# A change to a kernel

A Trainium2 kernel in raw Bass. Each change is traced through the code before it is run; then its result is given, and at the end why.

## The inputs

The reference program's inputs, by name, type and shape:

~~~text
x: float32 [32, 64, 256]
ctx_2048: float32 [32, 64, 256]
mask_1xSxS2_ff0: float32 [1, 64, 64]
L0_attn_Wq: float32 [256, 256]
L0_attn_Wk: float32 [256, 128]
L0_attn_Wv: float32 [256, 128]
L0_attn_Wo: float32 [256, 256]
L0_attn_lam_q1: float32 [8]
L0_attn_lam_k1: float32 [8]
L0_attn_lam_q2: float32 [8]
L0_attn_lam_k2: float32 [8]
L0_attn_g: float32 [16]
L0_xattn_W: float32 [64, 64]
L0_ffn_select_weight: float32 [8, 256, 8]
L0_ffn_select_mean_diff: float32 [8, 256]
L0_ffn_imp_center: float32 [8]
L0_ffn_imp_slope: float32 [8]
L0_ffn_lora_update: float32 [8, 256, 8]
L0_ffn_lora_degen: float32 [8, 256, 8]
L0_ffn_bias_w: float32 [8, 256]
L0_ffn_debias_w: float32 [8, 256]
L1_attn_A_log: float32 [32]
L1_attn_D: float32 [32]
L1_attn_B_w: float32 [64, 256]
L1_attn_B_b: float32 [64]
L1_attn_C_w: float32 [64, 256]
L1_attn_C_b: float32 [64]
L1_attn_dt_w: float32 [32, 256]
L1_attn_dt_b: float32 [32]
L1_attn_out_w: float32 [256, 256]
L1_attn_out_b: float32 [256]
L1_xattn_Wq: float32 [256, 2048]
L1_xattn_bq: float32 [2048]
L1_xattn_Wk: float32 [256, 512]
L1_xattn_bk: float32 [512]
L1_xattn_Wv: float32 [256, 512]
L1_xattn_bv: float32 [512]
L1_xattn_Wo: float32 [2048, 256]
L1_xattn_qn_w: float32 [128]
L1_xattn_kn_w: float32 [128]
L1_ffn_Wg: float32 [8, 256, 256]
L1_ffn_Wu: float32 [8, 256, 256]
L1_ffn_Wd: float32 [8, 256, 256]
L1_ffn_Ga: float32 [2, 256, 64]
L1_ffn_Gb: float32 [2, 64, 256]
L1_ffn_Ua: float32 [2, 256, 64]
L1_ffn_Ub: float32 [2, 64, 256]
L1_ffn_Da: float32 [2, 256, 64]
L1_ffn_Db: float32 [2, 64, 256]
L1_ffn_Wr: float32 [256, 8]
L1_ffn_temperature: float32 [1]
~~~

## The kernel

This version passes the check below. Parts that the changes do not touch are left out, as marked.

~~~python
import math
from contextlib import ExitStack
import numpy as np
import concourse.bass as bass
from concourse import mybir
F32 = mybir.dt.float32
F32R = mybir.dt.float32r
BF16 = mybir.dt.bfloat16
ALU = mybir.AluOpType
ACT = mybir.ActivationFunctionType
AX = mybir.AxisListType
P = 128
BATCH, SEQ, E = 32, 64, 256
TILES = BATCH * SEQ // P
# ... lines 15 to 22 left out
        self.nc, self.ctx, self.dram = nc, ctx, dram
        self.psum = ctx.enter_context(nc.psum_tensor("psum", [P, 8, 512], F32))
# ... lines 25 to 28 left out
    def sb(self, name, shape, dtype=F32):
        return self.ctx.enter_context(self.nc.sbuf_tensor(name, shape, dtype))
    def sem(self, name):
        self.semaphores.append(self.nc.alloc_semaphore(name=name))
        return self.semaphores[-1]
# ... lines 34 to 44 left out
        sb = lambda name, shape: scope.enter_context(nc.sbuf_tensor(f"{stage}_{name}", shape, F32))
        self.core = core
        self.sum2, self.half = sb("sum2", [P, TILES]), sb("half", [P, TILES])
# ... lines 48 to 76 left out
class FirstRows:
    PARTS = 4
    def __init__(self, core):
        self.core = core
# ... lines 81 to 87 left out
        core = self.core
# ... lines 89 to 92 left out
        core = self.core
# ... lines 94 to 98 left out
D_HEADS, D_KV_HEADS, D_HD = 16, 8, 8
# ... lines 100 to 102 left out
def differential_attention(core):
    nc, dram, ps, ident = core.nc, core.dram, core.psum, core.ident
    with ExitStack() as scope:
        sb = lambda name, shape, dt=F32: scope.enter_context(nc.sbuf_tensor(f"da_{name}", shape, dt))
        sem = lambda name: core.sem(f"da_{name}")
# ... lines 108 to 123 left out
        values = sb("values", [P, 2, D_KV_HEADS, 64])
# ... lines 125 to 133 left out
        loaded = sem("loaded")
        consts_set, lam_ready, lam_dots, lam_exps, wo_scaled, lam_steps = (
            sem(n) for n in ("consts_set", "lam_ready", "lam_dots", "lam_exps", "wo_scaled", "lam_steps"))
# ... lines 137 to 146 left out
        def pipeline(eng, turn):
            first, last = 1, TILES - 3
# ... lines 149 to 154 left out
        def started(t, first):
            return not isinstance(t, int) or t >= first
# ... lines 157 to 243 left out
        def _(dve):
# ... lines 245 to 251 left out
            heads = ps[:, 6:8, :].rearrange("p r (g c) -> p r g c", c=64)
            sums = [heads[:, r, :, 0:34].rearrange("p g (h d) -> p g h d", d=17)[:, :, :, D_DV] for r in range(2)]
            weighted = [heads[:, r, :, 0:34].rearrange("p g (h d) -> p g h d", d=17)[:, :, :, 0:D_DV] for r in range(2)]
            pair = lambda a: a.rearrange("p (g h) -> p g h", h=2)
# ... lines 256 to 437 left out
C_HEADS, C_HD = 8, 8
PARTS = 3
STACK = PARTS * C_HD
# ... lines 441 to 443 left out
RING = 4
V_COLS = 32
SELU_SCALE, SELU_ALPHA = 1.0507009873554805, 1.6732632423543772
def feature_attention(core):
    nc, dram, ps, ident = core.nc, core.dram, core.psum, core.ident
    with ExitStack() as scope:
        sb = lambda name, shape, dt=F32: scope.enter_context(nc.sbuf_tensor(f"fa_{name}", shape, dt))
        sem = lambda name: core.sem(f"fa_{name}")
# ... lines 452 to 461 left out
        values = sb("values", [P, RING, 2, 2 * C_HEADS, V_COLS])
# ... lines 463 to 473 left out
        loaded, ones_loaded, consts_set, cleared_values, scaled_rstd = (sem(n) for n in ("loaded", "ones_loaded", "consts_set", "cleared_values", "scaled_rstd"))
# ... lines 475 to 487 left out
        def pipeline(eng, turn):
            first, last = 1, TILES - 3
# ... lines 490 to 498 left out
        def started(t, first):
            return not isinstance(t, int) or t >= first
        @block.sync
        def _(sp):
# ... lines 503 to 508 left out
            def load(t, slot, round):
# ... lines 510 to 513 left out
                of = dram["q_parts"][:, groups, :].rearrange("r g f -> r (g f)")
                sp.dma_start(q_stack[0:PARTS * STACK, slot].rearrange("p b h f -> p (b h f)"),
                             of[:, None].to_broadcast([STACK, PARTS, 2 * C_HEADS * E])).then_inc(stacked[slot], 16)
                first = dram["k_parts"][0:STACK, groups, :].rearrange("r g f -> r (g f)")
                row = first.ap[0][0]
                of = bass.AP(first.tensor, first.offset, [[row, STACK], [C_HD * row, PARTS], [1, 2 * C_HEADS * E]])
# ... lines 520 to 702 left out
        def _(pe):
# ... lines 704 to 725 left out
            def mix(tile, slot, b, half):
                pe.wait_ge(exp_done, 8 * tile + (4 * b + 2 * half + 2))
                if half == 0:
                    if b or started(tile, 1):
                        pe.wait_ge(mixed_ready, 2 * tile + b)
                    pe.wait_ge(values_ready, tile + 1)
                for k in range(2):
                    for c in range(4):
                        h = 4 * half + c
                        done = nc.tensor.matmul(ps[32 * c:32 * c + 32, 6, half * E:(half + 1) * E], values[:, slot, k, 8 * b + h, :],
                                                probs[:, h // 2, h % 2, k, :], start=(k == 0), stop=(k == 1), skip_group_check=True)
                done.then_inc(mixed_done, 1)
# ... lines 738 to 750 left out
            def turn(t, ring, rounds, valid):
                def heads(b, g):
# ... lines 753 to 806 left out
F_N, F_S, F_H = 8, 8, 8
# ... lines 808 to 812 left out
def selected_update(core):
    nc, dram, ps, ident = core.nc, core.dram, core.psum, core.ident
    with ExitStack() as scope:
        sb = lambda name, shape, dt=F32: scope.enter_context(nc.sbuf_tensor(f"ff_{name}", shape, dt))
        sem = lambda name: core.sem(f"ff_{name}")
# ... lines 818 to 821 left out
        center, slope, first = sb("center", [P, F_N]), sb("slope", [P, F_N]), sb("first", [P, F_N])
# ... lines 823 to 827 left out
        raw, dist, gate, hot = (sb(name, [P, TILES, F_N]) for name in ("raw", "dist", "gate", "hot"))
# ... lines 829 to 832 left out
        loaded, zeroed, shift_step, shift_psum, shift_ready = (sem(n) for n in ("loaded", "zeroed", "shift_step", "shift_psum", "shift_ready"))
# ... lines 834 to 839 left out
        def pipeline(eng, turn, before):
            first, last = 2, TILES - before
# ... lines 842 to 850 left out
        def started(t, first):
            return not isinstance(t, int) or t >= first
# ... lines 853 to 1014 left out
LEVELS = SEQ.bit_length() - 1
S_GROUP = 4
S_GROUPS = TILES // S_GROUP
def state_space(core, staged):
    nc, dram, ps, ident = core.nc, core.dram, core.psum, core.ident
    with ExitStack() as scope:
        sb = lambda name, shape, dt=F32: scope.enter_context(nc.sbuf_tensor(f"ss_{name}", shape, dt))
        sem = lambda name: core.sem(f"ss_{name}")
# ... lines 1023 to 1041 left out
        weights_loaded, loaded, next_weights = (sem(n) for n in ("weights_loaded", "loaded", "next_weights"))
# ... lines 1043 to 1052 left out
        XT_BANK, SCORES_BANK, DT_BANK, SPANS_BANK = 0, 3, 4, 6
# ... lines 1054 to 1057 left out
        def pipeline(eng, turn, before):
            first = 3
# ... lines 1060 to 1068 left out
        def started(t, first):
            return not isinstance(t, int) or t >= first
# ... lines 1071 to 1107 left out
        def _(act):
            act.preload_act_table_set(EXP_LN)
            ln.on_scalar(act)
            def keep_xT(g):
# ... lines 1112 to 1114 left out
                for c in range(KC):
                    nc.scalar.copy(xT[:, g % 2, c], ps[:, XT_BANK + c, :]).then_inc(xT_ready, 1)
            def biased_bc(g):
# ... lines 1118 to 1120 left out
                nc.scalar.activation(bc[:, g % 2], ps[:, bc_bank(g), :], ACT.Identity, bias=bias_bc[:]).then_inc(bc_ready, 1)
            def softplus_tail(g):
# ... lines 1123 to 1125 left out
                nc.scalar.activation(dt_tail[:, of_group(g)], dt_tail[:, of_group(g)], ACT.Ln, bias=1.0).then_inc(tail_log, 1)
            def keep_scores(g):
                act.wait_ge(scored, g + 1)
                nc.scalar.copy(scoresT[:, of_group(g)].rearrange("p t q -> p (t q)"), ps[:, SCORES_BANK, :]).then_inc(scores_ready, 1)
# ... lines 1130 to 1142 left out
            act.wait_ge(loaded, LOADS)
# ... lines 1144 to 1159 left out
            def turn(t, place, valid):
                if valid(t):
                    act.wait_ge(y_psum, t + 1)
                    nc.scalar.copy(yT[:, place(0)], ps[:, 6, 0:E]).then_inc(yT_ready, 1)
            pipeline(act, turn, 2)
        @block.vector
        def _(dve):
# ... lines 1167 to 1189 left out
            def own_terms(g):
                dve.wait_ge(scores_ready, g + 1)
                nc.vector.tensor_tensor(same[:], scoresT[:, of_group(g)], ident[:, None, :].to_broadcast([P, S_GROUP, P]), ALU.mult).then_inc(own_step, 1)
# ... lines 1193 to 1200 left out
            def decayed_steps(g):
                dve.wait_ge(decay_ready, 2 * g + 2)
                nc.vector.tensor_tensor(decay_dt[:, of_group(g)], decay[:, of_group(g)],
                                        dt[:, of_group(g), None, :].to_broadcast([P, S_GROUP, LEVELS, S_HEADS]), ALU.mult).then_inc(decay_dt_ready, 1)
# ... lines 1205 to 1216 left out
            dve.wait_ge(loaded, LOADS)
# ... lines 1218 to 1235 left out
            def turn(t, place, valid):
                if valid(t):
# ... lines 1238 to 1240 left out
                    nc.vector.tensor_tensor(outputs[:].rearrange("p m (h d) -> p m h d", d=S_HD),
                                            ps[:, 3 * place(0):3 * place(0) + 3, :].rearrange("p k (m h d) -> p (k m) h d", m=2, d=S_HD),
                                            decay[:, t, :, :, None].to_broadcast([P, LEVELS, S_HEADS, S_HD]), ALU.mult).then_inc(outputs_ready, 1)
# ... lines 1244 to 1257 left out
        def _(pe):
# ... lines 1259 to 1288 left out
            def span(g):
# ... lines 1290 to 1292 left out
                for m in range(LEVELS):
                    k, at = SPANS_BANK + m // (LEVELS // 2), m % (LEVELS // 2)
# ... lines 1295 to 1302 left out
            pe.wait_ge(loaded, LOADS)
# ... lines 1304 to 1314 left out
            def turn(t, place, valid):
# ... lines 1316 to 1337 left out
                if valid(t):
                    pe.wait_ge(own_ready, t + 1)
                    pe.wait_ge(sums_ready, t + 1)
                    if isinstance(t, int) and t == 0:
                        pe.wait_ge(decay_ready, 2 * S_GROUPS)
                    for c in range(KC):
                        columns = slice(c * P, (c + 1) * P)
                        y = ps[:, 6, columns]
                        nc.tensor.matmul(y, own_rows[:, place(0), columns], ident[:], start=True, stop=False)
                        for m in range(LEVELS // 2):
                            done = nc.tensor.matmul(y, sums[:, place(0), m, columns], ident[:], start=False, stop=(m == LEVELS // 2 - 1))
                    done.then_inc(y_psum, 1)
            pipeline(pe, turn, 2)
G_HEADS, G_KV, G_HD = 16, 4, 128
G_GROUP = G_HEADS // G_KV
Q_COLS, KV_COLS = G_HEADS * G_HD, G_KV * G_HD
G_CHUNK = Q_COLS // G_KV
def three_passes(nc, out, lhsT, rhs, start, stop):
    for k, (i, j) in enumerate(((0, 0), (1, 0), (0, 1))):
        done = nc.tensor.matmul(out, lhsT[i], rhs[j], start=start and k == 0, stop=stop and k == 2)
    return done
def grouped_attention(core, raw):
    nc, dram, ps, ident = core.nc, core.dram, core.psum, core.ident
    with ExitStack() as scope:
        sb = lambda name, shape, dt=F32: scope.enter_context(nc.sbuf_tensor(f"ga_{name}", shape, dt))
        sem = lambda name: core.sem(f"ga_{name}")
        ln = RowNorm(core, "ga", scope)
        w_q_high, w_q_low = sb("w_q_high", [P, KC, Q_COLS], F32R), sb("w_q_low", [P, KC, Q_COLS], F32R)
# ... lines 1366 to 1372 stand in the diff
        xn, ctxT_k, ctxT_v = sb("xn", [P, E]), sb("ctxT_k", [P, KC, P]), sb("ctxT_v", [P, KC, P])
        ctxT_high, ctxT_low = sb("ctxT_high", [P, KC, P], F32R), sb("ctxT_low", [P, KC, P], F32R)
        xT_high, xT_low = sb("xT_high", [P, E], F32R), sb("xT_low", [P, E], F32R)
        q, q_scaled = sb("q", [P, Q_COLS]), sb("q_scaled", [P, Q_COLS])
        q_sum, q_log, q_inv = sb("q_sum", [P, G_HEADS]), sb("q_log", [P, G_HEADS]), sb("q_inv", [P, G_HEADS])
# ... lines 1378 to 1392 stand in the diff
        q_psum, q_ready, squares_ready, q_sums, q_logs, q_invs, q_scaled_ready, qT_psum, qT_ready = (
# ... lines 1394 to 1407 stand in the diff
            for t in range(-2, first):
                turn(t, lambda k: 0 <= k < TILES)
            with eng.Fori(first, last) as t:
                turn(t, lambda k: True)
            for t in range(last, TILES + 1):
                turn(t, lambda k: 0 <= k < TILES)
        def started(t, first):
            return not isinstance(t, int) or t >= first
        @block.sync
        def _(sp):
# ... lines 1418 to 1424 stand in the diff
            def turn(t, valid):
                if valid(t + 1):
                    if started(t, 0):
                        sp.wait_ge(k_psum, t + 1)
                    sp.dma_start(ctxT_k[:], ctx_rows[:, :, bass.ts(t + 1, P)]).then_inc(ctx_k_ready, 16)
                if valid(t):
                    if started(t, 1):
                        sp.wait_ge(v_psum, t)
                    sp.dma_start(ctxT_v[:], ctx_rows[:, :, bass.ts(t, P)]).then_inc(ctx_v_ready, 16)
                if isinstance(t, int) and t == -1:
                    sp.wait_ge(w_q_split, KC + 1)
                    sp.dma_start(raw[:].rearrange("p (h e) -> p h e", e=E), chunked(dram["ga_w_o"])).then_inc(w_o_loaded, 16)
            pipeline(sp, turn)
            sp.wait_ge(ctx_v_ready, 16 * TILES)
# ... lines 1439 to 1448 stand in the diff
                    columns = slice(HALF * G_HD * half, HALF * G_HD * (half + 1))
                    pool.wait_ge(q_invs, 2 * t + (half + 3))
                    nc.gpsimd.tensor_tensor(q_scaled[:, columns].rearrange("p (h d) -> p h d", d=G_HD), q[:, columns].rearrange("p (h d) -> p h d", d=G_HD),
                                            q_inv[:, heads, None].to_broadcast([P, HALF, G_HD]), ALU.mult).then_inc(q_scaled_ready, 1)
                if valid(t):
                    pool.wait_ge(ctx_highs, t + 1)
                    nc.gpsimd.tensor_tensor(ctxT_low[:], ctxT_v[:], ctxT_high[:].bitcast(F32), ALU.subtract).then_inc(ctx_lows, 1)
                if valid(t + 1):
                    scale_queries(0)
                    pool.wait_ge(k_highs, t + 2)
                    nc.gpsimd.tensor_tensor(k_low[:], k_squares[:], k_high[:].bitcast(F32), ALU.subtract).then_inc(k_lows, 1)
                    scale_queries(1)
                if isinstance(t, int) and t == -2:
                    pool.wait_ge(w_q_highs, 2)
                    nc.gpsimd.tensor_tensor(w_q_low[:, 1, Q_COLS // 2:], raw[:, KC * Q_COLS - Q_COLS // 2:],
                                            w_q_high[:, 1, Q_COLS // 2:].bitcast(F32), ALU.subtract).then_inc(w_q_split, 1)
                if isinstance(t, int) and t == -1:
# ... lines 1466 to 1472 stand in the diff
            act.preload_act_table_set(EXP_LN)
            ln.on_scalar(act)
            act.wait_ge(w_q_highs, 1)
            nc.scalar.copy(w_q_high[:, 1], raw[:, Q_COLS:]).then_inc(w_q_highs, 1)
# ... lines 1477 to 1479 left out
            def query_rms(n, half):
                heads = slice(HALF * half, HALF * (half + 1))
                act.wait_ge(q_sums, 2 * n + (half + 1))
                nc.scalar.activation(q_log[:, heads], q_sum[:, heads], ACT.Ln, bias=rms_eps[:], scale=1.0 / G_HD).then_inc(q_logs, 1)
                act.wait_ge(q_logs, 2 * n + (half + 1))
# ... lines 1485 to 1497 stand in the diff
                    act.wait_ge(ctx_v_ready, 16 * t + 16)
                    nc.scalar.copy(ctxT_high[:], ctxT_v[:]).then_inc(ctx_highs, 1)
# ... lines 1500 to 1516 left out
                if valid(t + 1):
                    act.wait_ge(k_psum, t + 2)
                    for j in range(G_KV):
                        done = nc.scalar.activation(k_raw[:, j * P:(j + 1) * P], ps[:, 2, j * P:(j + 1) * P], ACT.Identity, bias=bias_k[:, j:j + 1])
# ... lines 1521 to 1524 left out
                    nc.scalar.copy(k_high[:], k_squares[:]).then_inc(k_highs, 1)
                    query_rms(t + 1, 1)
                    act.wait_ge(k_sums, t + 2)
                    nc.scalar.activation(k_log[:], ps[:, 2, :], ACT.Ln, bias=rms_eps[:], scale=1.0 / G_HD).then_inc(k_logs, 1)
                    act.wait_ge(k_logs, t + 2)
                    nc.scalar.activation(k_inv[:], k_log[:], ACT.Exp, scale=-0.5).then_inc(k_invs, 1)
                if valid(t):
                    act.wait_ge(probsT_psum, t + 1)
                    nc.scalar.copy(probsT_high[:].rearrange("p (b c) -> p b c", b=2), ps[:, 4:6, :]).then_inc(probsT_highs, 1)
                def take_queries(g):
                    act.wait_ge(qT_psum, 4 * t + (g + 5))
                    nc.scalar.copy(qT[:, 4 * g:4 * g + 4].rearrange("p h t -> p (h t)"), ps[:, g % 2, :]).then_inc(qT_ready, 1)
# ... lines 1537 to 1539 left out
                if valid(t + 2):
                    act.wait_ge(xT_psum, t + 3)
                    nc.scalar.copy(xT_high[:], ps[:, 2, 0:E]).then_inc(xT_highs, 1)
                if valid(t + 1):
                    take_queries(2)
                    take_queries(3)
# ... lines 1546 to 1556 stand in the diff
            ln.on_vector(dve)
            nc.vector.memset(ones[:].bitcast(F32), 1.0)
            nc.vector.memset(rms_eps[:], RMS_EPS).then_inc(consts_set, 1)
# ... lines 1560 to 1566 stand in the diff
            def biased(n, g):
                dve.wait_ge(q_psum, 4 * n + (g + 1))
                nc.vector.tensor_tensor(q[:, g * G_CHUNK:(g + 1) * G_CHUNK], ps[:, g % 2, :], bias_q[:, g * G_CHUNK:(g + 1) * G_CHUNK],
                                        ALU.add).then_inc(q_ready, 1)
            def query_sums(n, half):
                columns = slice(HALF * G_HD * half, HALF * G_HD * (half + 1))
                dve.wait_ge(squares_ready, 4 * n + (2 * half + 2))
                nc.vector.tensor_reduce(q_sum[:, HALF * half:HALF * (half + 1)], q_scaled[:, columns].rearrange("p (h d) -> p h d", d=G_HD),
# ... lines 1575 to 1583 stand in the diff
                                        ALU.subtract).then_inc(w_q_split, 1)
            def gains():
                dve.wait_ge(loaded, LOADS)
                nc.vector.scalar_tensor_tensor(gain[:], gain_q[:], float(np.float32(1.0) / np.sqrt(np.float32(G_HD))), gain_k[:],
                                               ALU.mult, ALU.mult).then_inc(consts_set, 1)
                dve.wait_ge(consts_set, 2)
            def turn(t, valid):
                if isinstance(t, int) and t == -1:
# ... lines 1592 to 1601 stand in the diff
                if valid(t + 2):
                    ln.normalise(xn[:], t + 2).then_inc(xn_ready, 1)
                if valid(t):
                    if isinstance(t, int) and t == 0:
                        dve.wait_ge(w_v_split, 1)
                    dve.wait_ge(turned, t + 1)
                    nc.vector.tensor_tensor(probs[:], ps[:, 6:8, :].rearrange("p k (h s) -> p (k h) s", s=SEQ),
# ... lines 1609 to 1619 stand in the diff
                    query_sums(t + 1, 0)
                if isinstance(t, int) and t == -1:
                    dve.wait_ge(w_o_loaded, 16)
                    nc.vector.tensor_copy(w_o_high[:], raw[:].rearrange("p (h e) -> p h e", e=E)).then_inc(w_o_highs, 1)
# ... lines 1624 to 1628 left out
                if valid(t - 1):
                    mixed_low(t - 1, 2)
                    mixed_low(t - 1, 3)
# ... lines 1632 to 1645 left out
                if valid(t):
                    dve.wait_ge(probsT_highs, t + 1)
                    nc.vector.tensor_tensor(probsT_low[:].rearrange("p (b c) -> p b c", b=2), ps[:, 4:6, :],
                                            probsT_high[:].rearrange("p (b c) -> p b c", b=2).bitcast(F32), ALU.subtract).then_inc(probsT_lows, 1)
                if valid(t + 2):
                    dve.wait_ge(xT_highs, t + 3)
# ... lines 1652 to 1662 stand in the diff
        def _(pe):
            def query(n, g):
                if g >= 2:
                    pe.wait_ge(q_ready, 4 * n + (g - 1))
                for c in range(KC):
                    rows, columns = slice(c * P, (c + 1) * P), slice(g * G_CHUNK, (g + 1) * G_CHUNK)
# ... lines 1669 to 1682 stand in the diff
                    if started(t, 1):
                        pe.wait_ge(probsT_lows, t)
                    for j in range(G_KV):
                        pe.wait_ge(qT_ready, 4 * t + (j + 1))
                        for b in range(2):
                            half = slice(SEQ * b, SEQ * b + SEQ)
                            done = nc.tensor.matmul(ps[half, 4 + j // 2, (j % 2) * E:(j % 2 + 1) * E], kT[:, j * P + SEQ * b:j * P + SEQ * b + SEQ],
                                                    qT[:, 4 * j:4 * j + 4, SEQ * b:SEQ * b + SEQ], start=True, stop=True)
                    done.then_inc(scored, 1)
                if valid(t + 1):
                    if isinstance(t, int) and t == -1:
# ... lines 1694 to 1697 left out
                if valid(t):
                    pe.wait_ge(scoresT_ready, t + 1)
                    if started(t, 1):
                        pe.wait_ge(x_ready, t)
# ... lines 1702 to 1717 stand in the diff
                        pe.wait_ge(loaded, LOADS)
                        pe.wait_ge(consts_set, 2)
                    pe.wait_ge(ctx_k_ready, 16 * t + 32)
                    for j in range(G_KV):
                        for c in range(KC):
                            done = nc.tensor.matmul(ps[:, 2, j * P:(j + 1) * P], w_k[:, c, j * P:(j + 1) * P], ctxT_k[:, c],
# ... lines 1724 to 1734 stand in the diff
                            for weight in (w_o_high, w_o_low):
                                nc.tensor.matmul(ps[:, 6, 0:E], mixedT_high[:, h], weight[:, h], start=(h == 0 and weight is w_o_high), stop=False)
                    for j in range(G_KV):
                        pe.wait_ge(mixed_lows, 4 * t + (j - 3))
                        for h in range(4 * j, 4 * j + 4):
                            done = nc.tensor.matmul(ps[:, 6, 0:E], mixedT_low[:, h], w_o_high[:, h], start=False, stop=(h == G_HEADS - 1))
                    done.then_inc(out_psum, 1)
                if valid(t):
                    pe.wait_ge(probs_ready, t + 1)
                    if started(t, 1):
                        pe.wait_ge(mixed_lows, 4 * t)
                    for j in range(G_HEADS // 2):
# ... lines 1747 to 1753 left out
                def turn_queries(g):
# ... lines 1755 to 1759 left out
                    for h in range(4 * g, 4 * g + 4):
                        done = nc.tensor.transpose(ps[:, g % 2, (h % 4) * P:(h % 4 + 1) * P], q_scaled[:, h * G_HD:(h + 1) * G_HD], ident[:])
# ... lines 1762 to 1771 left out
                    done.then_inc(xT_psum, 1)
                if valid(t):
                    if isinstance(t, int) and t == 0:
# ... lines 1775 to 1781 stand in the diff
                    done.then_inc(v_psum, 1)
                if valid(t + 1):
                    turn_queries(2)
                    turn_queries(3)
            pipeline(pe, turn)
M_EXPERTS, M_FF = 8, 256
# ... lines 1788 to 1792 left out
def mixture(core):
    nc, dram, ps, ident = core.nc, core.dram, core.psum, core.ident
    with ExitStack() as scope:
        sb = lambda name, shape, dt=F32: scope.enter_context(nc.sbuf_tensor(f"mo_{name}", shape, dt))
        sem = lambda name: core.sem(f"mo_{name}")
        ln = RowNorm(core, "mo", scope)
        RAW, RING, LAG, MATRICES = 2, 2, 2, 3
# ... lines 1800 to 1802 left out
        raw = sb("raw", [P, RAW, MATRICES, KC, M_FF])
        w_high, w_low = (sb(name, [P, RING, MATRICES, KC, M_FF], F32R) for name in ("w_high", "w_low"))
        w_route = sb("w_route", [P, KC, M_EXPERTS])
        temperature, first = sb("temperature", [P, 1]), sb("first", [P, M_EXPERTS])
# ... lines 1807 to 1817 left out
        loaded, lora_loaded, xn_ready, xT_psum, xT_ready, xT_highs, xT_lows, routed, logits_ready, route_step, inverted = (
            sem(n) for n in ("loaded", "lora_loaded", "xn_ready", "xT_psum", "xT_ready", "xT_highs", "xT_lows", "routed",
# ... lines 1820 to 1835 left out
        def _(sp):
            def load_expert(e):
# ... lines 1838 to 1841 left out
                for k, name in enumerate(("gate", "up", "down")):
                    sp.dma_start(raw[:, e % RAW, k], chunked(dram[f"mo_w_{name}"][M_ORDER[e]])).then_inc(raw_loaded[e % RAW], 16)
            load_expert(0)
            for out, src in ((w_route[:], chunked(dram["mo_w_route"])), (temperature[:], dram["mo_temperature"].to_broadcast([P, 1])),
                             (first[:], dram["ff_first"])):
                sp.dma_start(out, src).then_inc(loaded, 16)
# ... lines 1848 to 1857 left out
        def _(pool):
            def x_low(p):
                pool.wait_ge(xT_highs, p + 1)
                pool.wait_ge(xT_ready, p + 1)
                nc.gpsimd.tensor_tensor(xT_low[:, p], xT[:, p % 4], xT_high[:, p].bitcast(F32), ALU.subtract).then_inc(xT_lows, 1)
            def add_lora(e):
                x = M_ORDER[e]
                for k in range(MATRICES):
                    pool.wait_ge(raw_loaded[e % RAW], EXPERT_LOADS * (e // RAW + 1))
                    pool.wait_ge(fold_kept, MATRICES * x + (k + 1))
                    nc.gpsimd.tensor_tensor(raw[:, e % RAW, k], raw[:, e % RAW, k], lora[:, x, k], ALU.add).then_inc(folded, 1)
            def weights_low(e):
                for k in range(MATRICES):
                    pool.wait_ge(w_highs, MATRICES * e + (k + 1))
                    nc.gpsimd.tensor_tensor(w_low[:, e % RING, k], raw[:, e % RAW, k], w_high[:, e % RING, k].bitcast(F32),
                                            ALU.subtract).then_inc(w_lows, 1)
# ... lines 1874 to 1880 left out
        def _(act):
            act.preload_act_table_set(EXP_LN)
            ln.on_scalar(act)
            def keep_xT(p):
# ... lines 1885 to 1888 left out
                nc.scalar.copy(xT[:, p % 4].rearrange("p c t -> p (c t)"), ps[:, TURN_BANK + p % 2, :]).then_inc(xT_ready, 1)
            def weight_high(e, k):
# ... lines 1891 to 1896 left out
                nc.scalar.copy(w_high[:, e % RING, k], raw[:, e % RAW, k]).then_inc(w_highs, 1)
            def keep_fold(j):
                act.wait_ge(folded_psum, j + 1)
                nc.scalar.copy(lora[:, j // MATRICES, j % MATRICES].rearrange("p c f -> p (c f)"), ps[:, TURN_BANK + j % 2, :]).then_inc(fold_kept, 1)
            def hold(s):
                act.wait_ge(down_psum, s + 1)
                nc.scalar.copy(held[:, s], ps[:, HELD_BANK, :]).then_inc(held_ready, 1)
            def middle_high(j):
                act.wait_ge(mid_ready, j + 1)
                nc.scalar.copy(mid_high[:, j // FT % 4, j % FT], mid[:, j % 4]).then_inc(mid_highs, 1)
# ... lines 1907 to 1912 left out
            for s in range(STEPS):
# ... lines 1914 to 1923 left out
                if s == 3:
                    act.wait_ge(routed, PAIRS)
                    nc.scalar.copy(logits[:], ps[:, LOGITS_BANK, 0:TILES * M_EXPERTS].rearrange("p (t e) -> p t e", t=TILES)).then_inc(logits_ready, 1)
# ... lines 1927 to 1944 left out
        def _(dve):
# ... lines 1946 to 1956 left out
            def first_low(k):
                dve.wait_ge(w_highs, k + 1)
                nc.vector.tensor_tensor(w_low[:, 0, k], raw[:, 0, k], w_high[:, 0, k].bitcast(F32), ALU.subtract).then_inc(first_lows, 1)
            def route(part):
                if part == 0:
                    dve.wait_ge(loaded, 3 * 16)
# ... lines 1963 to 1968 left out
                if part == 1:
# ... lines 1970 to 1974 left out
                    nc.vector.tensor_scalar(dist[:], gate[:], ZONE_CENTER, None, ALU.subtract).then_inc(route_step, 1)
# ... lines 1976 to 1980 left out
                if part == 2:
# ... lines 1982 to 1994 left out
                    nc.vector.tensor_tensor(rank[:], rank[:], every(first), ALU.mult).then_inc(route_step, 1)
                    dve.wait_ge(route_step, 12)
                    nc.vector.tensor_reduce(best[:], rank[:], AX.X, ALU.max).then_inc(route_step, 1)
                if part == 3:
# ... lines 1999 to 2007 left out
                    nc.vector.tensor_tensor(rank[:], rank[:], every(first), ALU.mult).then_inc(route_step, 1)
# ... lines 2009 to 2046 left out
            def middle_low(j):
                place = (slice(None), j // FT % 4, j % FT)
                dve.wait_ge(mid_highs, j + 1)
                nc.vector.tensor_tensor(mid_low[place], mid[:, j % 4], mid_high[place].bitcast(F32), ALU.subtract).then_inc(mid_lows, 1)
# ... lines 2051 to 2100 left out
        def _(pe):
# ... lines 2102 to 2111 left out
            def route_x(p):
                if p == 0:
                    pe.wait_ge(loaded, 3 * 16)
# ... lines 2115 to 2133 left out
            def widen(s):
# ... lines 2135 to 2141 left out
                for f in range(FT):
# ... lines 2143 to 2145 left out
                    for k in (GATE, UP):
                        for c in range(KC):
                            columns = slice(f * P, (f + 1) * P)
# ... lines 2149 to 2194 left out
def decoder(nc, dram):
    with ExitStack() as ctx:
        for name, count in (("q_parts", PARTS), ("k_parts", K_PARTS)):
            dram[name] = nc.dram_tensor(name, (count * C_HD, BATCH * C_HEADS, E), BF16, kind="Internal").ap()
        core = Core(nc, ctx, dram)
# ... lines 2200 to 2218 left out
def layout(inputs):
    a = {k: np.asarray(v) for k, v in inputs.items()}
    f32 = np.float32
    halves = a["L0_attn_Wq"].reshape(E, D_HEADS, 2, D_HD)
# ... lines 2223 to 2226 left out
    out = {
        "x": a["x"].reshape(BATCH * SEQ, E),
        "ctx": a["ctx_2048"].reshape(BATCH * SEQ, E),
# ... lines 2230 to 2240 left out
    w_out = np.zeros((2, SEQ, 2, SEQ), f32)
    for b in range(2):
        w_out[b, :, b] = a["L0_xattn_W"].T
    out["fa_w_out"] = w_out.reshape(P, P)
    out["fa_ones"] = np.ones((PARTS, RING * 2 * C_HEADS * E), f32)
    spread = lambda v: np.broadcast_to(v[None], (P, v.shape[0]))
    out["ff_w_in"] = np.concatenate([a["L0_ffn_select_weight"].transpose(1, 0, 2).reshape(E, F_SEL), a["L0_ffn_select_mean_diff"].T,
                                     a["L0_ffn_lora_update"].transpose(1, 0, 2).reshape(E, F_UPD)], axis=1)
    out["ff_debias"] = a["L0_ffn_debias_w"].T
    out["ff_w_back"] = np.concatenate([a["L0_ffn_lora_degen"].transpose(0, 2, 1).reshape(F_UPD, E), a["L0_ffn_bias_w"],
# ... lines 2251 to 2253 left out
    out["ss_w_bc"] = np.concatenate([a["L1_attn_B_w"].T, a["L1_attn_C_w"].T], axis=1)
    out["ss_bias_bc"] = np.concatenate([a["L1_attn_B_b"], a["L1_attn_C_b"]])[:, None]
    out["ss_w_dt"], out["ss_w_out"] = a["L1_attn_dt_w"].T, a["L1_attn_out_w"].T
# ... lines 2257 to 2261 left out
        half = 1 << level
        pivot = col // (2 * half) * (2 * half) + half - 1
        spans.append(((col <= pivot) & (row > col) & (row <= pivot)) | ((col > pivot) & (row > pivot) & (row <= col)))
        pairs.append((row // (2 * half) == col // (2 * half)) & (row <= pivot) & (col > pivot))
    out["ss_spans"], out["ss_pairs"] = np.stack(spans, axis=1).astype(f32), np.stack(pairs, axis=1).astype(f32)
# ... lines 2267 to 2273 stand in the diff
    out["mo_w_route"], out["mo_temperature"] = a["L1_ffn_Wr"], a["L1_ffn_temperature"][None]
    out["mo_w_gate"], out["mo_w_up"], out["mo_w_down"] = a["L1_ffn_Wg"], a["L1_ffn_Wu"], a["L1_ffn_Wd"]
    out["mo_lora_a"] = np.stack([a["L1_ffn_" + n].transpose(2, 0, 1) for n in ("Ga", "Ua", "Da")], axis=1)
# ... lines 2277 to 2281 left out
def kernel(**inputs):
# ... lines 2283 to 2286 left out
    dram = {n: nc.dram_tensor(f"in_{n}", v.shape, mybir.dt.from_np(v.dtype), kind="ExternalInput").ap() for n, v in arrays.items()}
    dram["out"] = nc.dram_tensor("out", (BATCH * SEQ, E), F32, kind="ExternalOutput").ap()
    decoder(nc, dram)
    result = run_bass_kernel_spmd(nc, [{f"in_{n}": v for n, v in arrays.items()}], core_ids=[0])
    return result.results[0]["out"].reshape(BATCH, SEQ, E)
~~~

## The check

Each version is built for the chip and then run in the instruction-level simulator with its race detector on. The run must end, and the outputs must be finite and agree with the reference within bounds. A version can fail by a data race, a semaphore race, a deadlock, NaN or inf, wrong values, a read of memory that it has not written, or a refusal by the build. The simulator fills memory that was never written with NaN and refuses most reads of bytes that still belong to an earlier tile. The race detector takes semaphore waits and drains, with what follows from them, as order. Queue order serves between TensorE's matmuls and transposes, except in the row-tile case below; on another engine it does not order a compute instruction's write after an earlier compute instruction's read, whatever the distance. It also counts as data races, when nothing orders them, two engines on one PSUM bank and 32-partition quadrant, reads included; two matmuls from different row tiles of one tiling mode into one bank and quadrant; and two Pool instructions in which different Q7 cores both read or both write the same 16 partitions, the cores being counted from each operand's start partition. A wait on an engine's compute instruction covers its earlier compute instructions. Most reads of SBUF or PSUM bytes last written under another tensor's name are refused, padding included.

## Change 1, to the kernel above

~~~diff
--- before.py
+++ after.py
@@ -1366,7 +1366,7 @@
         w_o_high, w_o_low = sb("w_o_high", [P, G_HEADS, E], F32R), sb("w_o_low", [P, G_HEADS, E], F32R)
         w_k = sb("w_k", [P, KC, KV_COLS])
         w_v_high, w_v_low = sb("w_v_high", [P, KC, KV_COLS], F32R), sb("w_v_low", [P, KC, KV_COLS], F32R)
-        bias_q, bias_v, bias_k = sb("bias_q", [P, Q_COLS]), sb("bias_v", [P, KV_COLS]), sb("bias_k", [P, G_KV])
+        bias_q, bias_v, bias_k = sb("bias_q", [P, Q_COLS]), sb("bias_v", [P, G_KV]), sb("bias_k", [P, G_KV])
         gain_q, gain_k, gain = sb("gain_q", [P, 1]), sb("gain_k", [P, 1]), sb("gain", [P, 1])
         mask = sb("mask", [P, SEQ])
         ones, rms_eps = sb("ones", [P, P], F32R), sb("rms_eps", [P, 1])
@@ -1378,15 +1378,14 @@
         qT = sb("qT", [P, G_HEADS, P])
         k_raw, k_squares, k_log, k_inv, kT = (sb(name, [P, KV_COLS]) for name in ("k_raw", "k_squares", "k_log", "k_inv", "kT"))
         k_high, k_low = sb("k_high", [P, KV_COLS], F32R), sb("k_low", [P, KV_COLS], F32R)
-        values = sb("values", [P, KV_COLS])
-        values_high, values_low = sb("values_high", [P, 2, KV_COLS], F32R), sb("values_low", [P, 2, KV_COLS], F32R)
+        values_high, values_low = sb("values_high", [P, KV_COLS], F32R), sb("values_low", [P, KV_COLS], F32R)
         scoresT = sb("scoresT", [P, G_HEADS * SEQ])
         probs = sb("probs", [P, G_HEADS, SEQ])
         w_v = probs[:].rearrange("p (c h) s -> p c (h s)", c=KC)
         top, total, inv = sb("top", [P, G_HEADS]), sb("total", [P, G_HEADS]), sb("inv", [P, G_HEADS])
         probsT_high, probsT_low = sb("probsT_high", [P, G_HEADS * SEQ], F32R), sb("probsT_low", [P, G_HEADS * SEQ], F32R)
         mixedT_high, mixedT_low = sb("mixedT_high", [P, G_HEADS, P], F32R), sb("mixedT_low", [P, G_HEADS, P], F32R)
-        loaded, w_o_loaded, consts_set, zeroed = (sem(n) for n in ("loaded", "w_o_loaded", "consts_set", "zeroed"))
+        loaded, w_o_loaded, consts_set = (sem(n) for n in ("loaded", "w_o_loaded", "consts_set"))
         w_q_highs, w_q_split, w_o_highs, w_o_split = (sem(n) for n in ("w_q_highs", "w_q_split", "w_o_highs", "w_o_split"))
         ctx_k_ready, ctx_v_ready, xn_ready, xT_psum, xT_highs, xT_ready = (
             sem(n) for n in ("ctx_k_ready", "ctx_v_ready", "xn_ready", "xT_psum", "xT_highs", "xT_ready"))
@@ -1394,14 +1393,17 @@
             sem(n) for n in ("q_psum", "q_ready", "squares_ready", "q_sums", "q_logs", "q_invs", "q_scaled_ready", "qT_psum", "qT_ready"))
         k_psum, k_ready, k_squared, k_highs, k_lows, k_sums, k_logs, k_invs, kT_ready = (
             sem(n) for n in ("k_psum", "k_ready", "k_squared", "k_highs", "k_lows", "k_sums", "k_logs", "k_invs", "kT_ready"))
-        w_v_highs, w_v_split, ctx_highs, ctx_lows, v_psum, v_ready, v_highs, v_lows = (
-            sem(n) for n in ("w_v_highs", "w_v_split", "ctx_highs", "ctx_lows", "v_psum", "v_ready", "v_highs", "v_lows"))
+        w_v_highs, w_v_split, ctx_highs, ctx_lows, v_psum, v_highs, v_lows = (
+            sem(n) for n in ("w_v_highs", "w_v_split", "ctx_highs", "ctx_lows", "v_psum", "v_highs", "v_lows"))
         scored, scoresT_ready, turned, masked, top_ready, shifted, exp_done, totals, inv_ready, probs_ready = (
             sem(n) for n in ("scored", "scoresT_ready", "turned", "masked", "top_ready", "shifted", "exp_done", "totals", "inv_ready", "probs_ready"))
         probsT_psum, probsT_highs, probsT_lows, mixed_psum, mixed_highs, mixed_lows, out_psum, x_ready, stats_done = (
             sem(n) for n in ("probsT_psum", "probsT_highs", "probsT_lows", "mixed_psum", "mixed_highs", "mixed_lows", "out_psum", "x_ready", "stats_done"))
         LOADS = 9 * 16
         HALF = G_HEADS // 2
+        W_O_PIECES = G_HEADS // 2
+        def mixed_of(j):
+            return ps[:, 4:6, (j % 2) * E:(j % 2 + 1) * E].rearrange("p b (h t) -> p b h t", h=G_GROUP)
         block = scope.enter_context(nc.Block())
         def pipeline(eng, turn):
             first, last = 1, TILES - 2
@@ -1418,7 +1420,7 @@
             ctx_rows = chunked(dram["ctxT"])
             for out, src in ((bias_q[:], dram["ga_bias_q"].to_broadcast([P, Q_COLS])),
                              (w_k[:], chunked(dram["ga_w_k"])), (w_v, chunked(dram["ga_w_v"])),
-                             (bias_v[:], dram["ga_bias_v"].to_broadcast([P, KV_COLS])), (bias_k[:], dram["ga_bias_k"]),
+                             (bias_v[:], dram["ga_bias_v"]), (bias_k[:], dram["ga_bias_k"]),
                              (gain_q[:], dram["ga_gain_q"]), (gain_k[:], dram["ga_gain_k"]),
                              (mask[0:SEQ], dram["mask"]), (mask[SEQ:P], dram["mask"])):
                 sp.dma_start(out, src).then_inc(loaded, 16)
@@ -1439,10 +1441,11 @@
             sp.wait_ge(loaded, LOADS)
         @block.gpsimd
         def _(pool):
-            nc.gpsimd.memset(values_high[:].bitcast(F32), 0.0).then_inc(zeroed, 1)
-            pool.wait_ge(zeroed, 1)
-            nc.gpsimd.memset(values_low[:].bitcast(F32), 0.0).then_inc(zeroed, 1)
-            pool.wait_ge(zeroed, 2)
+            def w_o_lows(first, last):
+                for piece in range(first, last):
+                    heads = slice(2 * piece, 2 * piece + 2)
+                    nc.gpsimd.tensor_tensor(w_o_low[:, heads], raw[:].rearrange("p (h e) -> p h e", e=E)[:, heads],
+                                            w_o_high[:, heads].bitcast(F32), ALU.subtract).then_inc(w_o_split, 1)
             def turn(t, valid):
                 def scale_queries(half):
                     heads = slice(HALF * half, HALF * (half + 1))
@@ -1466,7 +1469,9 @@
                     pool.wait_ge(w_v_highs, 1)
                     nc.gpsimd.tensor_tensor(w_v_low[:], w_v, w_v_high[:].bitcast(F32), ALU.subtract).then_inc(w_v_split, 1)
                     pool.wait_ge(w_o_highs, 1)
-                    nc.gpsimd.tensor_tensor(w_o_low[:], raw[:].rearrange("p (h e) -> p h e", e=E), w_o_high[:].bitcast(F32), ALU.subtract).then_inc(w_o_split, 1)
+                    w_o_lows(0, 2)
+                if isinstance(t, int) and t == 0:
+                    w_o_lows(2, W_O_PIECES)
             pipeline(pool, turn)
         @block.scalar
         def _(act):
@@ -1485,13 +1490,12 @@
                 nc.scalar.activation(q_inv[:, heads], q_log[:, heads], ACT.Exp, scale=-0.5).then_inc(q_invs, 1)
             def take_mixed(n, j):
                 act.wait_ge(mixed_psum, 4 * n + (j + 1))
-                nc.scalar.copy(mixedT_high[:, 4 * j:4 * j + 4].rearrange("p h (b t) -> p b h t", b=2),
-                               ps[:, 4 + j % 2, :].rearrange("p (b h t) -> p b h t", b=2, h=G_GROUP)).then_inc(mixed_highs, 1)
+                nc.scalar.activation(mixedT_high[:, 4 * j:4 * j + 4].rearrange("p h (b t) -> p b h t", b=2), mixed_of(j),
+                                     ACT.Identity, bias=bias_v[:, j:j + 1]).then_inc(mixed_highs, 1)
             def turn(t, valid):
                 if isinstance(t, int) and t == -1:
                     act.wait_ge(loaded, LOADS)
                     act.wait_ge(consts_set, 1)
-                    act.wait_ge(zeroed, 2)
                 if valid(t):
                     act.wait_ge(scored, t + 1)
                     nc.scalar.copy(scoresT[:].rearrange("p (b c) -> p b c", b=2), ps[:, 4:6, :]).then_inc(scoresT_ready, 1)
@@ -1546,11 +1550,8 @@
                 if isinstance(t, int) and t == -1:
                     nc.scalar.copy(w_v_high[:], w_v).then_inc(w_v_highs, 1)
                 if valid(t):
-                    act.wait_ge(v_ready, t + 1)
-                    for b in range(2):
-                        half = slice(SEQ * b, SEQ * b + SEQ)
-                        done = nc.scalar.copy(values_high[half, b, :], values[half])
-                    done.then_inc(v_highs, 1)
+                    act.wait_ge(v_psum, t + 1)
+                    nc.scalar.copy(values_high[:], ps[:, 3, :]).then_inc(v_highs, 1)
             pipeline(act, turn)
         @block.vector
         def _(dve):
@@ -1560,7 +1561,6 @@
             nc.vector.tensor_copy(w_q_high[:, 0], raw[:, 0:Q_COLS]).then_inc(w_q_highs, 1)
             dve.wait_ge(w_q_highs, 1)
             nc.vector.tensor_tensor(w_q_low[:, 0], raw[:, 0:Q_COLS], w_q_high[:, 0].bitcast(F32), ALU.subtract).then_inc(w_q_split, 1)
-            dve.wait_ge(zeroed, 2)
             dve.wait_ge(ln.ready, 1)
             dve.sem_inc(x_ready, 1)
             across = lambda a: a[:, :, None].to_broadcast([P, G_HEADS, SEQ])
@@ -1575,9 +1575,10 @@
                                         AX.X, ALU.add).then_inc(q_sums, 1)
             def mixed_low(n, j):
                 dve.wait_ge(mixed_highs, 4 * n + (j + 1))
-                halves = [half[:, G_GROUP * j:G_GROUP * (j + 1)].rearrange("p h (b t) -> p b h t", b=2) for half in (mixedT_high, mixedT_low)]
-                nc.vector.tensor_tensor(halves[1], ps[:, 4 + j % 2, :].rearrange("p (b h t) -> p b h t", b=2, h=G_GROUP),
-                                        halves[0].bitcast(F32), ALU.subtract).then_inc(mixed_lows, 1)
+                for b in range(2):
+                    high, low = (half[:, G_GROUP * j:G_GROUP * (j + 1), SEQ * b:SEQ * (b + 1)] for half in (mixedT_high, mixedT_low))
+                    done = nc.vector.scalar_tensor_tensor(low, mixed_of(j)[:, b], bias_v[:, j:j + 1], high.bitcast(F32), ALU.add, ALU.subtract)
+                done.then_inc(mixed_lows, 1)
             def split_rest():
                 dve.wait_ge(w_q_highs, 2)
                 nc.vector.tensor_tensor(w_q_low[:, 1, 0:Q_COLS // 2], raw[:, Q_COLS:Q_COLS + Q_COLS // 2], w_q_high[:, 1, 0:Q_COLS // 2].bitcast(F32),
@@ -1592,10 +1593,7 @@
                     gains()
                 if valid(t - 1):
                     dve.wait_ge(v_highs, t)
-                    for b in range(2):
-                        half = slice(SEQ * b, SEQ * b + SEQ)
-                        done = nc.vector.tensor_tensor(values_low[half, b, :], values[half], values_high[half, b, :].bitcast(F32), ALU.subtract)
-                    done.then_inc(v_lows, 1)
+                    nc.vector.tensor_tensor(values_low[:], ps[:, 3, :], values_high[:].bitcast(F32), ALU.subtract).then_inc(v_lows, 1)
                 if valid(t + 1):
                     biased(t + 1, 0)
                     biased(t + 1, 1)
@@ -1609,11 +1607,12 @@
                                             mask[:, None, :].to_broadcast([P, G_HEADS, SEQ]), ALU.add).then_inc(masked, 1)
                     dve.wait_ge(masked, t + 1)
                     nc.vector.tensor_reduce(top[:], probs[:], AX.X, ALU.max).then_inc(top_ready, 1)
+                if valid(t - 1):
+                    mixed_low(t - 1, 0)
+                    mixed_low(t - 1, 1)
+                if valid(t):
                     dve.wait_ge(top_ready, t + 1)
                     nc.vector.tensor_tensor(probs[:], probs[:], across(top), ALU.subtract).then_inc(shifted, 1)
-                if valid(t - 1):
-                    mixed_low(t - 1, 0)
-                    mixed_low(t - 1, 1)
                 if valid(t + 1):
                     biased(t + 1, 2)
                     biased(t + 1, 3)
@@ -1652,11 +1651,6 @@
                     nc.vector.tensor_tensor(xT_low[:], ps[:, 2, 0:E], xT_high[:].bitcast(F32), ALU.subtract).then_inc(xT_ready, 1)
                 if isinstance(t, int) and t == -2:
                     split_rest()
-                if valid(t):
-                    dve.wait_ge(v_psum, t + 1)
-                    if started(t, 1):
-                        dve.wait_ge(v_lows, t)
-                    nc.vector.tensor_tensor(values[:], ps[:, 3, :], bias_v[:], ALU.add).then_inc(v_ready, 1)
             pipeline(dve, turn)
             dve.wait_ge(stats_done, TILES)
         @block.tensor
@@ -1669,14 +1663,16 @@
                     done = three_passes(nc, ps[:, g % 2, :], (xT_high[:, rows], xT_low[:, rows]), (w_q_high[:, c, columns], w_q_low[:, c, columns]),
                                         start=(c == 0), stop=(c == KC - 1))
                 done.then_inc(q_psum, 1)
-            def mix(n, j):
-                if j >= 2:
-                    pe.wait_ge(mixed_lows, 4 * n + (j - 1))
-                for b in range(2):
-                    of, columns = slice(j * G_HD, (j + 1) * G_HD), slice(j * E, (j + 1) * E)
-                    done = three_passes(nc, ps[:, 4 + j % 2, b * E:(b + 1) * E], (values_high[:, b, of], values_low[:, b, of]),
-                                        (probsT_high[:, columns], probsT_low[:, columns]), start=True, stop=True)
-                done.then_inc(mixed_psum, 1)
+            def mix(n, pair):
+                if pair:
+                    pe.wait_ge(mixed_lows, 4 * n + 2)
+                for j in (2 * pair, 2 * pair + 1):
+                    of, columns, at = slice(j * G_HD, (j + 1) * G_HD), slice(j * E, (j + 1) * E), slice((j % 2) * E, (j % 2 + 1) * E)
+                    for k, (value, prob) in enumerate(((values_high, probsT_high), (values_low, probsT_high), (values_high, probsT_low))):
+                        for b in range(2):
+                            half = slice(SEQ * b, SEQ * b + SEQ)
+                            done = nc.tensor.matmul(ps[:, 4 + b, at], value[half, of], prob[half, columns], start=(k == 0), stop=(k == 2))
+                    done.then_inc(mixed_psum, 1)
             def turn(t, valid):
                 if valid(t):
                     pe.wait_ge(kT_ready, t + 1)
@@ -1702,16 +1698,14 @@
                     for j in range(G_HEADS // 2):
                         done = nc.tensor.transpose(ps[:, 6 + j // 4, (j % 4) * P:(j % 4 + 1) * P], scoresT[:, j * P:(j + 1) * P], ident[:])
                     done.then_inc(turned, 1)
+                if valid(t - 1):
+                    pe.wait_ge(v_lows, t)
+                    pe.wait_ge(probsT_lows, t)
+                    mix(t - 1, 0)
                 if valid(t + 1):
                     query(t + 1, 2)
                     query(t + 1, 3)
                 if valid(t - 1):
-                    pe.wait_ge(v_lows, t)
-                    pe.wait_ge(probsT_lows, t)
-                    if valid(t):
-                        pe.wait_ge(scoresT_ready, t + 1)
-                        pe.wait_ge(masked, t + 1)
-                    mix(t - 1, 0)
                     mix(t - 1, 1)
                 if valid(t + 1):
                     if isinstance(t, int) and t == -1:
@@ -1724,11 +1718,8 @@
                                                     start=(c == 0), stop=(c == KC - 1))
                     done.then_inc(k_psum, 1)
                 if valid(t - 1):
-                    mix(t - 1, 2)
-                    mix(t - 1, 3)
-                if valid(t - 1):
                     if isinstance(t, int) and t == 1 or not isinstance(t, int):
-                        pe.wait_ge(w_o_split, 1)
+                        pe.wait_ge(w_o_split, W_O_PIECES)
                     for j in range(G_KV):
                         pe.wait_ge(mixed_highs, 4 * t + (j - 3))
                         for h in range(4 * j, 4 * j + 4):
@@ -1775,7 +1766,7 @@
                         pe.wait_ge(w_v_split, 1)
                     pe.wait_ge(ctx_lows, t + 1)
                     if started(t, 1):
-                        pe.wait_ge(v_ready, t)
+                        pe.wait_ge(v_lows, t)
                     for c in range(KC):
                         done = three_passes(nc, ps[:, 3, :], (ctxT_high[:, c], ctxT_low[:, c]), (w_v_high[:, c], w_v_low[:, c]),
                                             start=(c == 0), stop=(c == KC - 1))
@@ -2267,7 +2258,7 @@
     out["ctxT"] = out["ctx"].T
     for name in ("q", "k", "v", "o"):
         out["ga_w_" + name] = a["L1_xattn_W" + name]
-    out["ga_bias_q"], out["ga_bias_v"] = a["L1_xattn_bq"][None], a["L1_xattn_bv"][None]
+    out["ga_bias_q"], out["ga_bias_v"] = a["L1_xattn_bq"][None], a["L1_xattn_bv"].reshape(G_KV, G_HD).T
     out["ga_bias_k"] = a["L1_xattn_bk"].reshape(G_KV, G_HD).T
     out["ga_gain_q"], out["ga_gain_k"] = a["L1_xattn_qn_w"][:, None], a["L1_xattn_kn_w"][:, None]
     out["mask"] = a["mask_1xSxS2_ff0"][0]
~~~

### Trace

1. Hunks in order.
 - `bias_v` goes from [P,512] to [P,4].
 - `values` goes. `values_high/low` go from [P,2,512] to [P,512]. The semaphores `zeroed` and `v_ready` go.
 - `W_O_PIECES = 8`. `mixed_of(j)` is columns (j%2)*256.. of both banks 4 and 5.
 - sync: the `bias_v` load is direct.
 - Pool: two memsets leave, and the `w_o_low` split becomes 8 pieces, 2 at t=-1 and 6 at t=0.
 - ACT: `take_mixed` becomes an Identity activation with bias over `mixed_of(j)`. `wait_ge(zeroed, 2)` goes. `values_high` is copied straight from bank 3.
 - DVE: `mixed_low` is two `scalar_tensor_tensor` over `mixed_of(j)[:, b]`. `values_low` reads bank 3. `mixed_low(t-1, 0/1)` moves before the shift. The biased `values` block goes.
 - PE: `mix(n, pair)` uses 64-row operands, with batch b into bank 4+b. It moves before `query(t+1, 2)`, and its `scoresT_ready` and `masked` waits go. `w_o_split` is awaited at 8, and the V projection waits on `v_lows`.
 - layout: `ga_bias_v` becomes [128,4].

2. Bias placement. The old code added bias to the values. The new one adds `bias_v[:, j]` to the mixed output, whose partition is the head dimension. `reshape(G_KV, G_HD).T` gives [128,4], column j for KV head j. This equals the old result if each row of probabilities sums to 1. The names `inv_ready` and `probs_ready` point that way, but the normalising lines are left out. The load count is bias_q, w_k, w_v, bias_v, bias_k, gain_q, gain_k and two masks: 9, as `LOADS = 9 * 16` says. ACT waits `loaded` at t=-1 and DVE does so in `gains()`.

3. Memsets removed: does any read need the zeros? The old matmul took all 128 rows, so the other half had to be 0. Now `value[half, of]` takes 64 rows only, and ACT's `values_high[:]` and DVE's `values_low[:]` write all 128 rows first. PE waits `v_lows` t, which follows `v_highs` t. Nothing unwritten is read.

4. Row tiles and accumulation. b=0 uses rows 0-63 into bank 4, b=1 rows 64-127 into bank 5. Each bank sees one row tile during mix. For each j the order per bank is k=0 with start, k=1, k=2 with stop, so the group is closed before the next j's start clears that bank's bits. Values and row tiles hold.

5. Operand forms. `scalar_tensor_tensor` has one PSUM tensor (`mixed_of(j)[:, b]`), a [P,1] SBUF scalar and one SBUF tensor. The page on PSUM in the Trainium skill limits a VectorE instruction to one PSUM tensor input, which is kept. Shapes are [128,4,64] throughout. The activation has three free dims (2,4,64) on both sides.

6. Bank 3. Could ACT and DVE read it together? DVE's `values_low` waits `v_highs` t, after ACT's copy. PE's next V projection waits `v_lows` t, after DVE's read. ACT overwrites `values_high` only after `v_psum` t+1, and PE issues that projection after `mix(t-1, ...)`. Ordered.

7. Bank 6 with the `masked` wait gone: the output projection writes `ps[:, 6, 0:E]`, which DVE reads while masking. Pair 1 waits `mixed_lows` 4n+2 first. DVE now increments that after its `masked` instruction of the same turn, and a wait on an engine's compute instruction covers its earlier compute instructions. That line closes it. For banks 4 and 5 at the start of mix, the transposes wait `scoresT_ready` t+1, and `probsT_lows` t covers DVE's last read.

8. `w_o_low`: pieces 0-1 at t=-1 and 2-7 at t=0 give 8 increments, and PE waits 8 at t=1 before the first use. This closes at once.

9. Inside a pair, turn t=1, n=0, pair 0. PE runs j=0: six matmuls into banks 4 and 5, columns 0:256, all four quadrants. `done.then_inc(mixed_psum, 1)` stands inside the j loop, so `mixed_psum` becomes 1. With no wait in between, PE runs j=1: six matmuls into the same banks 4 and 5, columns 256:512. ACT's `take_mixed(0, 0)` waits only `act.wait_ge(mixed_psum, 4 * n + (j + 1))`, that is 1. It then reads `mixed_of(0)`, banks 4 and 5, all partitions. Could the two overlap? The wait is met exactly when PE goes on to j=1. Before the change j=0 lay in bank 4 and j=1 in bank 5, so the two engines were in different banks. The columns are now disjoint, but the banks and quadrants are shared. The Trainium skill's PSUM page says such an access by two engines collides even at disjoint columns.

10. Might a wait in the unprinted ACT lines hold `take_mixed(n, 0)` back until j=1 is done? The next PE marks after mix pair 0 are the `q_psum` of `query(t+1, 2)` and of `query(t+1, 3)`, then things behind `mix(t-1, 1)`. DVE's `biased(t+1, 2)` comes after `mixed_low(t-1, 0)`, which itself needs `take_mixed(n, 0)`. Pair 1 needs `mixed_lows` 4n+2, so it needs `take_mixed` too. A wait on any of those results would be a cycle. Only a direct wait on `q_psum` or a higher `mixed_psum` would order it. The printed code has `q_psum` awaited by DVE and the lower `mixed_psum` by ACT.

11. Second pair of engines: `mixed_low(0, 0)` on DVE waits `mixed_highs` 1 and reads banks 4 and 5. ACT's `take_mixed(0, 1)` waits `mixed_psum` 2 and reads banks 4 and 5. Neither waits for the other in the printed lines. Read against read also counts. PE's j=1 writes are likewise unordered with a DVE read in the printed lines, since DVE waits only for ACT, and ACT may pass early, which its wait permits. In a middle turn the counts are 4n+1 and 4n+2, the same picture. Pair 1 repeats it with j=2 and j=3, though there unprinted waits could order ACT behind PE.

12. Deadlock by the DVE move: the shift now follows `mixed_low(t-1, 0/1)`, so ACT must take those before its exponential waits `shifted`. ACT's call sites are left out, so this stays open and is not assumed.

13. Weighing. Values, initial writes, row tiles, banks 3 and 6, and piece counts hold. The unclosed place is the layout that spreads every j over banks 4 and 5 while the per-j handshakes between PE, ACT and DVE stay as they were for one bank per j. It is first met at t=1, when PE writes j=1 as ACT reads j=0. A possible deadlock in ACT's unprinted order ranks below it. The forecast is a PSUM bank conflict reported as a data race.

Verdict before the run: it fails with a data race (chance of passing: 8 in 100).

### Result

The version failed with a data race.

~~~text
PsumBankConflict: PSUM bank conflict (core 0): Activation READ(psum) and the earlier PE WRITE(psum) both use PSUM bank 4, partitions 0-31, and nothing orders them: the earlier instruction is PE instruction #3601 and engine Activation is only synchronized with PE instructions through #3596.
Prior Instruction I-7276 :  PE Matmult out=[dt.float32@psum_set+2304:[[4096, 128], [1, 256]]] in=[dt.float32r@ga_probsT_low_set+256:[[1024, 64], [1, 256]], dt.float32r@ga_values_high_set+128:[[512, 64], [1, 128]]] start_tensor_calc=False stop_tensor_calc=True tile_size=(64, 128) tile_position=(0, 0) 
Current Instruction I-6584 : ACT Activation wait:S[ga_mixed_psum]>=R[Activation_tmp_6581] out=[dt.float32r@ga_mixedT_high_set:[[2048, 128], [64, 2], [128, 4], [1, 64]]] in=[dt.float32@psum_set+2048:[[4096, 128], [512, 2], [1, 256]], dt.float32@ga_bias_v_set:[[4, 128], [1, 1]], 1, 0] func=ActivationFunctionType.Identity  update:S[ga_mixed_highs]++1
~~~

## Trying a fix

Steps 9 and 11 found it: ACT I-6584 reads `mixed_of(0)`, covered through PE #3596, against PE #3601, the last bank-4 matmul of j=1. Both `take_mixed` and `mixed_low` must wait for the whole pair's count, mending PE against ACT and ACT against DVE in both pairs.

~~~diff
--- before.py
+++ after.py
@@ -1490,5 +1490,5 @@
                 nc.scalar.activation(q_inv[:, heads], q_log[:, heads], ACT.Exp, scale=-0.5).then_inc(q_invs, 1)
             def take_mixed(n, j):
-                act.wait_ge(mixed_psum, 4 * n + (j + 1))
+                act.wait_ge(mixed_psum, 4 * n + (2 * (j // 2) + 2))
                 nc.scalar.activation(mixedT_high[:, 4 * j:4 * j + 4].rearrange("p h (b t) -> p b h t", b=2), mixed_of(j),
                                      ACT.Identity, bias=bias_v[:, j:j + 1]).then_inc(mixed_highs, 1)
@@ -1575,5 +1575,5 @@
                                         AX.X, ALU.add).then_inc(q_sums, 1)
             def mixed_low(n, j):
-                dve.wait_ge(mixed_highs, 4 * n + (j + 1))
+                dve.wait_ge(mixed_highs, 4 * n + (2 * (j // 2) + 2))
                 for b in range(2):
                     high, low = (half[:, G_GROUP * j:G_GROUP * (j + 1), SEQ * b:SEQ * (b + 1)] for half in (mixedT_high, mixedT_low))
~~~

The waits become 4n+2 for j=0 and 1, and 4n+4 for j=2 and 3. PE finishes a pair, ACT reads it, DVE reads it, and PE writes the next after `mixed_lows` 4n+2. No new wait stands inside a PE pair. The main risk is ACT's unprinted order: if its exponential precedes `take_mixed(n, 0)`, the moved DVE shift deadlocks. An ACT wait between the pair's calls is a smaller risk, so passing is likely. Chance of passing: 77 in 100.

The patched version passed the check.

The pass confirms in the simulator that both waits together remove the reported conflict without a deadlock; no chip run was made. The patch cures the fault and keeps the new layout. It gives up only ACT's start on the first result while PE writes the second, and DVE's start before ACT's second read, both in shared banks. No run tested the `mixed_highs` line alone. The forecast's remarks on ACT's order rested on left-out lines.

## Why change 1 failed

The rule that decides the case is that two engines with nothing ordering them can collide on one PSUM bank and quadrant even at disjoint columns, reads included. The Trainium skill's page on PSUM states it.

Before the change `4 + j % 2` put successive j in different banks, so one increment per j was enough. The old `mixed_lows, 4 * n + (j - 1)` wait guarded the reuse of each bank.

On a chip, where the accesses overlap, that page gives `PSUM_COLLISION` and mostly wrong data for the colliding read.

The trace in hindsight. Step 9 decided it, with the right engines, bank and pair. Step 1 is loose: mix "moves before `query(t+1, 2)`" holds for `mix(t-1, 0)` only; `mix(t-1, 1)` stands after `query(t+1, 3)`.

Step 10 could not see ACT's remaining lines; the message settles that none orders the reported pair. Step 11's ACT against DVE reads is likely a second conflict, which no run reported; the patched version orders them with its second edit. Step 12's possible deadlock also rested on left-out lines; the patched version keeps the changed DVE order and ends. Step 2's row sums of 1 were a guess from names; the pass supports them in the simulator.

To carry over. When a PSUM layout change puts successive results into the same banks, check that each engine's access is ordered, before or after, against every other engine's reads and writes of those banks and quadrants, not just of its own columns.
